# A change to a kernel

A Trainium2 kernel in raw Bass. Each change is traced through the code before it is run; then its result is given, and at the end why.

## The inputs

From the reference program:

~~~python
kernel_name = 'mk_seq_postln_d4_jaxref_r8_f5fa50'
~~~

The reference program's inputs, by name, type and shape:

~~~text
L0_attn_data: float32 [4, 1024, 128]
L0_attn_W1: float32 [1, 128]
L0_attn_b1: float32 [128]
L0_attn_W2: float32 [256, 128]
L0_ffn_w1: float32 [512, 128]
L0_ffn_b1: float32 [512]
L0_ffn_w2: float32 [128, 512]
L0_ffn_b2: float32 [128]
L1_attn_Wq: float32 [128, 1024]
L1_attn_bq: float32 [1024]
L1_attn_Wk: float32 [128, 1024]
L1_attn_bk: float32 [1024]
L1_attn_Wv: float32 [128, 1024]
L1_attn_bv: float32 [1024]
L1_attn_Wo: float32 [1024, 128]
L1_attn_bo: float32 [128]
L1_ffn_W_fc: float32 [512, 128]
L1_ffn_ln_w: float32 [512]
L1_ffn_ln_b: float32 [512]
L1_ffn_W_proj: float32 [128, 512]
L2_attn_Wq: float32 [128, 128]
L2_attn_Wk: float32 [128, 128]
L2_attn_Wv: float32 [128, 128]
L2_attn_Wo: float32 [128, 128]
L2_attn_Wf1: float32 [128, 8]
L2_attn_Wf2: float32 [8, 128]
L2_attn_Wg1: float32 [128, 8]
L2_attn_Wg2: float32 [8, 128]
L2_attn_norm_weight: float32 [128]
L2_ffn_W1: float32 [4, 128, 512]
L2_ffn_b1: float32 [4, 512]
L2_ffn_W2: float32 [4, 512, 128]
L2_ffn_b2: float32 [4, 128]
L2_ffn_Wu: float32 [128, 1]
L2_ffn_bu: float32 [1]
L3_attn_W_in: float32 [256, 128]
L3_attn_W_dt: float32 [16, 128]
L3_attn_b_dt: float32 [16]
L3_attn_W_B: float32 [1024, 128]
L3_attn_W_C: float32 [1024, 128]
L3_attn_W_out: float32 [128, 128]
L3_attn_A_log: float32 [16]
L3_ffn_W_up: float32 [64, 1024]
L3_ffn_A_up: float32 [64, 64, 32]
L3_ffn_B_up: float32 [64, 64, 32]
L3_ffn_scale_up: float32 [1]
L3_ffn_bias_up: float32 [4096]
L3_ffn_W_down: float32 [64, 4096]
L3_ffn_A_down: float32 [64, 32, 64]
L3_ffn_B_down: float32 [64, 32, 64]
L3_ffn_scale_down: float32 [1]
L3_ffn_bias_down: float32 [1024]
~~~

## The kernel

This version passes the check below. Parts that the changes do not touch are left out, as marked.

~~~python
from contextlib import ExitStack
import concourse.bass as bass
from concourse import mybir
from concourse.alu_op_type import AluOpType as ALU
F32 = mybir.dt.float32
U32 = mybir.dt.uint32
ACT = mybir.ActivationFunctionType
AX = mybir.AxisListType
ds = bass.ds
P = 128
T = 4096
BATCH = 4
SEQ = T // BATCH
CH = 512
NCH = T // CH
BIG = 1.0e30
LN_EXP = "natural_log_exp_and_others"
HALF = 4
def act_wait(act, sem, value):
    act.wait_ge(sem, value)
    act.nop(nofuse=True)
def pe_wait(pe, sem, value):
    pe.wait_ge(sem, value)
    pe.nop(nofuse=True)
class Core:
    def __init__(self, nc, ctx):
        self.nc, self.ctx = nc, ctx
        self.arena = ctx.enter_context(nc.sbuf_tensor("arena", [P, 53200], F32))
        self.psum = ctx.enter_context(nc.psum_tensor("psum", [P, 8 * 512], F32))
        self.bank = [self.psum[:, 512 * i:512 * i + 512] for i in range(8)]
        self.X = self.arena[:, 0:T]
        self.Y = self.arena[:, T:2 * T]
        at = 2 * T
        self.ident = self.arena[:, at:at + P]
        self.ones = self.arena[:, at + P:at + 2 * P]
        self.mean = self.arena[:, at + 2 * P:at + 3 * P]
        self.eps5 = self.arena[:, at + 3 * P:at + 3 * P + 1]
# ... lines 38 to 49 left out
    def sem(self, name):
        return self.ctx.enter_context(self.nc.semaphore(name))
# ... lines 52 to 62 left out
    def half_way(self, eng, clears=False):
# ... lines 64 to 80 left out
class Places:
    def __init__(self, core, at):
        self.core, self.at = core, at
    def __call__(self, *shape):
        n = 1
        for d in shape:
            n *= d
        v = self.core.cut(self.at, *shape)
# ... lines 89 to 95 stand in the diff
    lv = [place(CH) for _ in range(2)]
    rs = [place(CH) for _ in range(2)]
    ps_mean, ps_var = c.bank[0:2], c.bank[2:4]
    s_mean = [c.sem(f"ln_mean{u}") for u in range(2)]
    s_xc = [c.sem(f"ln_xc{u}") for u in range(2)]
# ... lines 101 to 103 left out
    s_rs = [c.sem(f"ln_rs{u}") for u in range(2)]
    ROUNDS = NCH // 2
    def col(i, u):
        return ds(i * (2 * CH) + (u * CH - 2 * CH), CH)
    def tensor(pe, layer):
        base = ROUNDS * layer
# ... lines 110 to 116 stand in the diff
    def vector(dve, layer):
        base = ROUNDS * layer
        dve.wait_ge(*y_done(layer))
# ... lines 120 to 126 stand in the diff
            dve.wait_ge(c.s_x, i * 2 + NCH * layer)
    def scalar(act, layer):
        base = ROUNDS * layer
        act.preload_act_table_set(LN_EXP)
        with act.Fori(1, ROUNDS + 1) as i:
            for u in range(2):
                act_wait(act, s_xc[u], i + base)
                act.activation(sq[u], xc[u], ACT.Square).then_inc(s_sq[u], 1)
            for u in range(2):
                act_wait(act, s_var[u], i + base)
                act.activation(lv[u], ps_var[u][:, :], ACT.Ln, bias=c.eps5).then_inc(s_lv[u], 1)
# ... lines 138 to 141 left out
def x_ready(c, layer):
    return (c.s_x, NCH * layer) if layer else (c.s_xload, 16)
def similarity_layer(c, d, layer):
    place = Places(c, c.free_at)
# ... lines 146 to 149 left out
    sq = [place(CH) for _ in range(2)]
    mx = [place(CH) for _ in range(2)]
    sd = [place(CH) for _ in range(2)]
    rs = [place(CH) for _ in range(2)]
# ... lines 154 to 162 left out
    sp = [place(CH) for _ in range(2)]
# ... lines 164 to 166 left out
    ps_o = c.bank[6:8]
    take = c.layer_sems(layer)
    S = lambda n: take("sim_" + n)
    s_w, s_sq, s_ss, s_mx, s_sd, s_rs, s_n = S("w"), S("sq"), S("ss"), S("mx"), S("sd"), S("rs"), S("n")
    s_nt, s_sim, s_cnt, s_dg, s_z, s_zb, s_r = S("nt"), S("sim"), S("cnt"), S("dg"), S("z"), S("zb"), S("r")
    s_az, s_ez, s_lz, s_sp, s_o, s_y = S("az"), S("ez"), S("lz"), S("sp"), S("o"), S("y")
# ... lines 173 to 179 left out
    def tensor(pe):
# ... lines 181 to 186 left out
        with pe.Fori(1, BATCH + 1) as b:
            def project(h):
                pe.wait_ge(s_sp, b * 2 + (h - 1))
                pe.matmul(ps_o[h][:, :], W2a, xs[h], start=True, stop=False)
                pe.matmul(ps_o[h][:, :], W2b, sp[h], start=False, stop=True).then_inc(s_o, 1)
# ... lines 192 to 277 left out
    return dict(sync=sync, tensor=tensor, vector=vector, scalar=scalar, done=(s_y, NCH))
def binary_ffn_layer(c, d, layer):
    HC = 4
    place = Places(c, c.free_at)
# ... lines 282 to 288 left out
    ps_t = c.bank[6:8]
    ps_h = c.bank[0:4]
    ps_o = c.bank[4:6]
    take = c.layer_sems(layer)
# ... lines 293 to 299 stand in the diff
        sp.dma_start(b1, d["L0_ffn_b1"]).then_inc(s_w, 16)
        sp.dma_start(b2, d["L0_ffn_b2"]).then_inc(s_w, 16)
    def vector(dve):
        dve.wait_ge(*x_ready(c, layer))
        dve.wait_ge(s_w, 64)
        dve.tensor_reduce(al1, w1, AX.X, ALU.add, apply_absolute_value=True).then_inc(s_b, 1)
        dve.tensor_reduce(al2, w2, AX.X, ALU.add, apply_absolute_value=True).then_inc(s_b, 1)
# ... lines 307 to 359 left out
    return dict(sync=sync, tensor=tensor, vector=vector, scalar=scalar, done=(s_y, NCH))
def ternary_ffn_layer(c, d, layer):
    HC = 4
    place = Places(c, c.free_at)
# ... lines 364 to 374 left out
    sq = [place(CH) for _ in range(HC)]
    sd, rs, tmp = place(CH), place(CH), place(CH)
    ps_h = c.bank[0:4]
    ps_mu, ps_var, ps_o, ps_t = c.bank[4], c.bank[5], c.bank[6], c.bank[7]
    take = c.layer_sems(layer)
    S = lambda n: take("ter_" + n)
    s_w, s_a, s_gs, s_q, s_t, s_tc, s_h, s_g, s_mu, s_gc, s_sq, s_var, s_sd, s_o, s_rs, s_y = [S(n) for n in (
        "w", "a", "gs", "q", "t", "tc", "h", "g", "mu", "gc", "sq", "var", "sd", "o", "rs", "y")]
# ... lines 383 to 468 left out
    return dict(sync=sync, tensor=tensor, vector=vector, scalar=scalar, done=(s_y, NCH))
def expert_ffn_layer(c, d, layer):
    E, HC = 4, 4
    place = Places(c, c.free_at)
# ... lines 473 to 476 left out
    wur = place(P)
# ... lines 478 to 484 left out
    ps_o = c.bank[4:6]
    ps_u = c.bank[6]
    take = c.layer_sems(layer)
    S = lambda n: take("exp_" + n)
    s_w, s_wu, s_u, s_us, s_ui, s_we, s_h, s_r, s_o, s_ye, s_ac, s_y = [S(n) for n in (
# ... lines 490 to 498 left out
    def vector(dve):
# ... lines 500 to 502 left out
        with dve.Fori(1, NCH + 1) as i:
# ... lines 504 to 514 left out
            for e in range(E):
# ... lines 516 to 520 left out
                if e:
                    dve.tensor_tensor(acc, acc, ye[e % 2], ALU.add).then_inc(s_ac, 1)
                    dve.wait_ge(s_ac, i * (E - 1) + (e + 1 - E))
            dve.tensor_tensor(c.Y[:, ds(i * CH - CH, CH)], acc, c.X[:, ds(i * CH - CH, CH)], ALU.add).then_inc(s_y, 1)
            dve.wait_ge(s_y, i)
    def scalar(act):
        with act.Fori(1, NCH + 1) as i:
            act_wait(act, s_u, i)
            act.activation(u_, ps_u, ACT.Sigmoid, bias=bu).then_inc(s_us, 1)
            for n in range(E * HC):
                act_wait(act, s_h, i * (E * HC) + (n + 1 - E * HC))
                act.activation(h[n % 8], ps_h[n % 4], ACT.Relu, bias=b1[:, n:n + 1]).then_inc(s_r, 1)
# ... lines 533 to 540 stand in the diff
                    pe.matmul(ps_h[n % 4], w1[:, e, k * P:k * P + P], c.X[:, ds(i * CH - CH, CH)],
                              start=True, stop=True).then_inc(s_h, 1)
            def down(e):
                for k in range(HC):
                    n = e * HC + k
                    pe.wait_ge(s_r, i * (E * HC) + (n + 1 - E * HC))
                    if k == 0 and e >= 2:
                        pe.wait_ge(s_ye, i * E + (e - 1 - E))
                    mm = pe.matmul(ps_o[e % 2], w2[:, n, :], h[n % 8], start=(k == 0), stop=(k == HC - 1))
# ... lines 550 to 552 left out
                down(e)
            pe.wait_ge(s_ye, i * E)
    return dict(sync=sync, tensor=tensor, vector=vector, scalar=scalar, done=(s_y, NCH))
# ... lines 556 to 603 stand in the diff
            sp.dma_start(wqkv[:, n, :], d["L1_attn_" + w]).then_inc(s_w, 16)
            sp.dma_start(bias[32 * n:32 * n + 1, :], d["L1_attn_" + b]).then_inc(s_w, 16)
# ... lines 606 to 763 stand in the diff
    wf2, wg2 = place(P), place(P)
    wo = place(P)
    nw = place(1)
# ... lines 767 to 771 left out
    fg1 = place(CH)
    vrow = place(CH)
    kv = place(CH)
# ... lines 775 to 781 stand in the diff
    S = lambda n: take("lin_" + n)
    (s_w, s_p, s_pa, s_vr, s_vc, s_kr, s_kv, s_fr, s_st, s_qr, s_qs, s_o, s_og, s_sq, s_ms, s_sd, s_rs, s_on, s_wo,
     s_y) = [S(n) for n in ("w", "p", "pa", "vr", "vc", "kr", "kv", "fr", "st", "qr", "qs", "o", "og", "sq", "ms",
                            "sd", "rs", "on", "wo", "y")]
    HALVES = SEQ // CH
    loads = [(w[:, 0, :], "L2_attn_Wq"), (w[:, 1, :], "L2_attn_Wk"), (w[:, 2, :], "L2_attn_Wv"), (wfg1, "Wfg1"),
             (wf2[0:16, :], "Wf2_0"), (wg2[0:16, :], "Wg2_0"), (wo, "L2_attn_Wo"), (nw, "L2_attn_norm_weight"),
             (sel_k, "sel_k"), (sel_v, "sel_v"), (sel_o, "sel_o"), (head_mean, "head_mean")]
    def sync(sp):
        sp.wait_ge(*x_ready(c, layer))
# ... lines 792 to 865 left out
    def scalar(act):
        with act.Fori(1, BATCH + 1) as b:
            for hf in range(HALVES):
                n = chunk(b, hf)
                for piece, (dst, func) in enumerate([
                        (act5[:, 0, :], ACT.Silu), (act5[:, 1, :], ACT.Silu), (act5[:, 2, :], ACT.Copy),
                        (fg1[0:16, :], ACT.Copy), (act5[:, 3, :], ACT.Sigmoid), (act5[:, 4, :], ACT.Sigmoid)]):
                    act_wait(act, s_p, n * 6 + (piece + 1))
                    src = ps_p[piece % 2]
                    act.activation(dst, src[0:16, :] if piece == 3 else src, func).then_inc(s_pa, 1)
                for j in range(G):
                    m = n * G + j
                    act_wait(act, s_vr, m + 1)
                    act_wait(act, s_kv, m + 1)
                    act.activation(vrow, ps_v, ACT.Copy).then_inc(s_vc, 1)
# ... lines 881 to 889 stand in the diff
    TPB = SEQ // P
    place = Places(c, c.norm_at)
    wcat = place(272)
    wB, wC = place(H * N), place(H * N)
    wout = place(P)
    bdt, nega = place(H), place(H)
    later = place(P)
    upto = place(P)
    since = place(L)
# ... lines 899 to 906 stand in the diff
    Bk = place(H * N)
    eD = place(H * L)
    W = place(H * L)
# ... lines 910 to 915 left out
    ps_c = c.bank[0][:, 0:272]
# ... lines 917 to 927 left out
    S = lambda n: take("ssm_" + n)
# ... lines 929 to 931 left out
     s_G, s_W, s_xe, s_st, s_S, s_off, s_yd, s_y1, s_tr, s_tc, s_o, s_y, s_z, s_zero) = [S(n) for n in names]
# ... lines 933 to 940 left out
    def tile(b, r):
        return b * TPB + (r - TPB)
    def vector(dve):
# ... lines 944 to 947 left out
        with dve.Fori(1, BATCH + 1) as b:
            for r in range(TPB):
# ... lines 950 to 970 left out
                for ch in range(2):
# ... lines 972 to 976 left out
                    dve.tensor_tensor(hv(stn, PD), hv(state, PD),
                                      tot[:, ch, :].unsqueeze(2).to_broadcast([P, 8, PD]),
                                      ALU.mult).then_inc(s_S, 1)
# ... lines 980 to 985 stand in the diff
                                  sm[:, 0:16].rearrange("p (j o) -> p o j", o=2).unsqueeze(3).to_broadcast([P, 2, 8, PD]),
                                  ALU.mult).then_inc(s_y1, 1)
# ... lines 988 to 994 stand in the diff
                dve.wait_ge(s_y, n + 1)
    def gpsimd(pool):
        with pool.Fori(1, T // P + 1) as i:
            pool.wait_ge(s_A, i)
            pool.wait_ge(s_w, 16 * len(loads))
            for odd in range(2):
                pool.tensor_tensor(arow[:, 8 * odd:8 * odd + 8, :], A[:, odd::2].unsqueeze(2).to_broadcast([P, 8, L]),
# ... lines 1002 to 1007 stand in the diff
            act_wait(act, s_dt, i * 6 - 5)
            act.activation(dte, dtb, ACT.Abs).then_inc(s_dt, 1)
            act_wait(act, s_dt, i * 6 - 3)
            act.activation(dte, dte, ACT.Exp, scale=-1.0).then_inc(s_dt, 1)
            act_wait(act, s_dt, i * 6 - 2)
            act.activation(dtl, dte, ACT.Ln, bias=1.0).then_inc(s_dt, 1)
            for half in range(2):
                act_wait(act, s_BT, i * 2 + (half - 1))
                act.activation(BT[:, half * 512:half * 512 + 512], ps_BT[:, half * 512:half * 512 + 512],
                               ACT.Copy).then_inc(s_bc, 1)
            for half in range(2):
                act_wait(act, s_CT, i * 2 + (half - 1))
                act.activation(CT[:, half * 512:half * 512 + 512], ps_CT[:, half * 512:half * 512 + 512],
                               ACT.Copy).then_inc(s_cc, 1)
            act_wait(act, s_sm, i)
            act.activation(sm, ps_s, ACT.Exp).then_inc(s_se, 1)
            for odd in range(2):
                half_p = slice(64 * odd, 64 * odd + 64)
                act.activation(tot[half_p, :, :], ps_tot[half_p, :, :, odd], ACT.Exp).then_inc(s_se, 1)
            for half in range(2):
                act_wait(act, s_Bk, i * 2 + (half - 1))
                act.activation(Bk[:, half * 512:half * 512 + 512], ps_Bk[:, half * 512:half * 512 + 512],
                               ACT.Copy).then_inc(s_kc, 1)
            for half in range(2):
# ... lines 1032 to 1038 stand in the diff
        pe.wait_ge(s_w, 16 * len(loads))
        with pe.Fori(1, T // P + 1) as i:
            pe_wait(pe, s_xt, i)
            pe.matmul(ps_c, xt, wcat, start=True, stop=True).then_inc(s_c, 1)
            for dst, wgt, s in ((ps_BT, wB, s_BT), (ps_CT, wC, s_CT)):
                for half in range(2):
                    for j in range(half * 4, half * 4 + 4):
# ... lines 1046 to 1065 left out
            for h in range(H):
                rows = slice(64 * (h % 2), 64 * (h % 2) + 64)
                for ch in range(2):
                    at = (h // 2) * P + ch * L
# ... lines 1070 to 1075 left out
            for ch in range(2):
                rows = slice(64 * ch, 64 * ch + 64)
# ... lines 1078 to 1082 left out
            for ch in range(2):
                if ch:
                    pe_wait(pe, s_S, i * 4 - 2)
                for h in range(H):
                    rows = slice(64 * (h % 2), 64 * (h % 2) + 64)
                    at = (h // 2) * P + ch * L
# ... lines 1089 to 1092 left out
            for ch in range(2):
                rows = slice(64 * ch, 64 * ch + 64)
# ... lines 1095 to 1103 left out
    return dict(sync=sync, tensor=tensor, vector=vector, scalar=scalar, gpsimd=gpsimd, done=(s_y, T // P))
def kron_experts_layer(c, d, layer):
    E, R, F = 64, 32, 64
    NS = T // 8
    NT = NS // P
    GS = 4
    PAIRS = P // GS // 2
    place = Places(c, c.free_at)
# ... lines 1112 to 1127 left out
    row = place(2 * P).bitcast(U32)
# ... lines 1129 to 1139 left out
    S = lambda n: take("kron_" + n)
# ... lines 1141 to 1143 left out
     s_hg, s_d1, s_td, s_d2, s_yd, s_y, s_yb, s_hz) = [S(n) for n in names]
# ... lines 1145 to 1169 left out
        for table, rows in ((upB, R), (upA, R), (dnB, F), (dnA, F)):
# ... lines 1171 to 1325 left out
    return dict(sync=sync, tensor=tensor, vector=vector, scalar=scalar, done=(s_y, 4 * NT + 1))
def layouts(np, a):
# ... lines 1328 to 1354 left out
    group, row = np.arange(8).reshape(1, 8, 1), np.arange(P).reshape(1, 1, P)
# ... lines 1356 to 1367 left out
    same = f[:, None] // 64 == f[None, :] // 64
# ... lines 1369 to 1384 left out
def build(nc, d, out, layers, start=0):
    with ExitStack() as ctx:
        c = Core(nc, ctx)
# ... lines 1388 to 1394 stand in the diff
            sp.dma_start(c.X, d["xT"]).then_inc(c.s_xload, 16)
            for layer, part in enumerate(plan):
                if layer == HALF:
                    c.half_way(sp)
                if "sync" in part:
                    part["sync"](sp)
            sp.wait_ge(*x_ready(c, len(plan)))
            sp.dma_start(out, c.X).then_inc(c.s_out, 16)
            sp.wait_ge(c.s_out, 16)
        @block.gpsimd
        def _(pool):
            pool.memset(c.ident, 0.0).then_inc(c.s_const, 1)
            pool.wait_ge(c.s_const, 1)
            pool.affine_select(out=c.ident, in_=c.ident, compare_op=ALU.not_equal, fill=1.0, base=0,
                               pattern=[[-1, P]], channel_multiplier=1).then_inc(c.s_ident, 1)
# ... lines 1410 to 1435 left out
        def _(pe):
            pe.wait_ge(c.s_ones, 3)
            pe.wait_ge(c.s_ident, 1)
            for layer, part in enumerate(plan):
                if layer == HALF:
                    c.half_way(pe)
                part["tensor"](pe)
                ln_tensor(pe, layer)
LAYERS = [similarity_layer, binary_ffn_layer, outer_attention_layer, ternary_ffn_layer,
          linear_attention_layer, expert_ffn_layer, state_space_layer, kron_experts_layer]
def kernel(**inputs):
    import numpy as np
    import concourse.bacc as _bacc
    from concourse.bass_utils import run_bass_kernel_spmd as _run
    nc = _bacc.Bacc("TRN2", target_bir_lowering=False, num_devices=1)
    lay = layouts(np, inputs)
# ... lines 1452 to 1460 left out
~~~

## The check

Each version is built for the chip and then run in the instruction-level simulator with its race detector on. The run must end, and the outputs must be finite and agree with the reference within bounds. A version can fail by a data race, a semaphore race, a deadlock, NaN or inf, wrong values, a read of memory that it has not written, or a refusal by the build. The simulator fills memory that was never written with NaN and refuses most reads of bytes that still belong to an earlier tile.

## Change 1, to the kernel above

~~~diff
--- before.py
+++ after.py
@@ -89,7 +89,7 @@
         self.at += n
         assert self.at <= 53200, self.at
         return v
-def layer_norm(c, y_done):
+def layer_norm(c, y_done, y_of):
     place = Places(c, c.norm_at)
     xc = [place(CH) for _ in range(2)]
     sq = [place(CH) for _ in range(2)]
@@ -110,7 +110,7 @@
         pe.wait_ge(*y_done(layer))
         with pe.Fori(1, ROUNDS + 1) as i:
             for u in range(2):
-                pe.matmul(ps_mean[u][:, :], c.mean, c.Y[:, col(i, u)], start=True, stop=True).then_inc(s_mean[u], 1)
+                pe.matmul(ps_mean[u][:, :], c.mean, y_of(layer)[:, col(i, u)], start=True, stop=True).then_inc(s_mean[u], 1)
             for u in range(2):
                 pe.wait_ge(s_sq[u], i + base)
                 pe.matmul(ps_var[u][:, :], c.mean, sq[u], start=True, stop=True).then_inc(s_var[u], 1)
@@ -120,7 +120,7 @@
         with dve.Fori(1, ROUNDS + 1) as i:
             for u in range(2):
                 dve.wait_ge(s_mean[u], i + base)
-                dve.tensor_tensor(xc[u], c.Y[:, col(i, u)], ps_mean[u][:, :], ALU.subtract).then_inc(s_xc[u], 1)
+                dve.tensor_tensor(xc[u], y_of(layer)[:, col(i, u)], ps_mean[u][:, :], ALU.subtract).then_inc(s_xc[u], 1)
             for u in range(2):
                 dve.wait_ge(s_rs[u], i + base)
                 dve.tensor_tensor(c.X[:, col(i, u)], xc[u], rs[u], ALU.mult).then_inc(c.s_x, 1)
@@ -293,7 +293,6 @@
     S = lambda n: take("bin_" + n)
     s_w, s_sg, s_b, s_t, s_tc, s_h, s_g, s_o, s_y = [S(n) for n in ("w", "sg", "b", "t", "tc", "h", "g", "o", "y")]
     def sync(sp):
-        sp.wait_ge(*x_ready(c, layer - 1 if layer else 0))
         sp.wait_ge(*x_ready(c, layer))
         sp.dma_start(w1, d["L0_ffn_w1"].rearrange("(c p) d -> p c d", p=P)).then_inc(s_w, 16)
         sp.dma_start(w2, d["L0_ffn_w2"]).then_inc(s_w, 16)
@@ -533,8 +532,7 @@
     def tensor(pe):
         pe.wait_ge(s_wu, 1)
         with pe.Fori(1, NCH + 1) as i:
-            if True:
-                pe.matmul(ps_u, wur, c.X[:, ds(i * CH - CH, CH)], start=True, stop=True).then_inc(s_u, 1)
+            pe.matmul(ps_u, wur, c.X[:, ds(i * CH - CH, CH)], start=True, stop=True).then_inc(s_u, 1)
             def up(e):
                 for k in range(HC):
                     n = e * HC + k
@@ -556,48 +554,71 @@
 def outer_attention_layer(c, d, layer):
     H, C, Q = 16, 64, 8
     HC = H * C
-    NB = C // Q
     NT = T // P
-    order = list(range(NB - 1, -1, -1))
-    width = [Q * (b + 1) for b in range(NB)]
+    ORDER = [7, 5, 3, 1, 6, 4, 2, 0]
+    NB = len(ORDER)
+    LONG = (0, 4)
+    BY_ROWS = 8
+    width = [Q * (b + 1) for b in ORDER]
+    SLOT = [0, 2, 3, 4, 1, 2, 3, 4]
+    FREE = [4, 5, 6, 7, 8, 9, 10, 11]
     place = Places(c, c.norm_at)
-    slots = [place(H * Q * width[NB - 1 - s]) for s in range(4)]
+    early = Places(c, T)
+    slots = [place(H * Q * max(width[k] for k in range(NB) if SLOT[k] == s)) for s in range(5)]
     wqkv = place(3, HC)
     wo = place(HC // P, P)
     bias = place(HC)
     kqv = [place(3, HC) for _ in range(2)]
-    cmax = [place(HC) for _ in range(2)]
-    cmin = place(HC)
+    nmax = [place(HC) for _ in range(2)]
+    kmin = place(HC)
+    attT = kmin.rearrange("p (a b) -> p a b", b=P)
     xt = [place(P) for _ in range(2)]
-    den = place(HC)
-    attT = place(HC // P, P)
-    resets = place(HC)
+    den = [place(HC) for _ in range(2)]
     bo = place(1)
+    own = {s: early(H * Q * Q) for s in (2, 3, 4)}
+    resets = early(HC)
     rmax = resets[:, 0:HC // 2].bitcast(mybir.dt.bfloat16)
     rmin = resets[:, HC // 2:HC].bitcast(mybir.dt.bfloat16)
-    ps_p = c.bank[0:2]
-    ps_n = c.psum[:, 2 * 512:4 * 512]
-    ps_t = c.psum[:, 4 * 512:6 * 512]
+    ps_p = c.bank[0:2] + c.bank[6:8]
+    ps_n = c.bank[2:4]
+    ps_d = c.bank[4:6]
+    ps_t = c.psum[:, 6 * 512:8 * 512]
     ps_o = c.bank[6][:, 0:P]
     take = c.layer_sems(layer)
     S = lambda n: take("att_" + n)
-    (s_w, s_rst, s_xt, s_pj, s_kqv, s_cm, s_m, s_s, s_sub, s_e, s_d, s_pv, s_r, s_rd, s_at, s_tr, s_trc, s_wo, s_y,
-     s_mx, s_ld) = [S(n) for n in ("w", "rst", "xt", "pj", "kqv", "cm", "m", "s", "sub", "e", "d", "pv", "r", "rd", "at",
-                             "tr", "trc", "wo", "y", "mx", "ld")]
+    (s_w, s_rst, s_xt, s_pj, s_kqv, s_cm, s_mx, s_nm, s_s, s_sub, s_e, s_d, s_pv, s_pvp, s_r, s_ds, s_ld, s_rd, s_at,
+     s_tr, s_trc, s_wo, s_y, s_own) = [S(n) for n in (
+         "w", "rst", "xt", "pj", "kqv", "cm", "mx", "nm", "s", "sub", "e", "d", "pv", "pvp", "r", "ds", "ld", "rd", "at",
+         "tr", "trc", "wo", "y", "own")]
     K_, Q_, V_ = 0, 1, 2
-    SLOTS = 4
+    SUMS = {}
+    for k in [k for k in range(NB) if k not in LONG]:
+        SUMS[k] = max(SUMS.values(), default=0) + (2 if ORDER[k] else 1)
+    PV = max(SUMS.values())
     def scores(k):
-        w = width[order[k]]
-        return slots[k % SLOTS][:, 0:H * Q * w].rearrange("p (h q k) -> p h q k", h=H, q=Q)
+        w = width[k]
+        return slots[SLOT[k]][:, 0:H * Q * w].rearrange("p (h q k) -> p h q k", h=H, q=Q)
+    def mixed(v, k):
+        return v[:, BY_ROWS:H] if k in LONG else v
+    def own_keys(k):
+        return own[SLOT[k]].rearrange("p (h q k) -> p h q k", h=H, q=Q)
     def heads(v):
         return v.rearrange("p (h c) -> p h c", h=H)
     def over_keys(v, k):
-        b, w = order[k], width[order[k]]
-        return heads(v)[:, :, b * Q:b * Q + Q].unsqueeze(3).to_broadcast([P, H, Q, w])
-    def over_queries(v, k):
-        return heads(v)[:, :, 0:width[order[k]]].unsqueeze(2).to_broadcast([P, H, Q, width[order[k]]])
-    def tile(i, u):
-        return i * 2 + (u - 2)
+        b = ORDER[k]
+        return heads(v)[:, :, b * Q:b * Q + Q].unsqueeze(3).to_broadcast([P, H, Q, width[k]])
+    def over_queries(v, k, lo, hi):
+        return heads(v)[:, :, lo:hi].unsqueeze(2).to_broadcast([P, H, Q, hi - lo])
+    def half_of(v, f):
+        return v.rearrange("p (h b f q) -> p h b f q", h=H, b=4, f=2)[:, :, :, 1 - f, :]
+    def half_bank(bank):
+        return bank.rearrange("p (b h q) -> p h b q", b=4, h=H)
+    def tiles(eng, one):
+        one(0, 0, True, False)
+        with eng.Fori(1, NT // 2) as i:
+            one(i * 2 - 1, 1, False, False)
+            one(i * 2, 0, False, False)
+        one(NT - 1, 1, False, True)
     def sync(sp):
         sp.wait_ge(*x_ready(c, layer))
         for n, (w, b) in enumerate((("Wk", "bk"), ("Wq", "bq"), ("Wv", "bv"))):
@@ -606,158 +627,264 @@
         sp.dma_start(wo, d["L1_attn_Wo"].rearrange("(c p) n -> p c n", p=P)).then_inc(s_w, 16)
         sp.dma_start(bo, d["L1_attn_bo"]).then_inc(s_w, 16)
     def vector(dve):
+        def row_maxima(n, u):
+            dve.wait_ge(s_kqv, n * 6 + 4)
+            dve.tensor_tensor_scan(nmax[u], rmax, kqv[u][:, K_, :], -BIG, ALU.add, ALU.max).then_inc(s_cm, 1)
+            dve.tensor_tensor_scan(kmin, rmin, kqv[u][:, K_, :], BIG, ALU.add, ALU.min).then_inc(s_cm, 1)
+            dve.wait_ge(s_cm, n * 2 + 2)
+            for v in (nmax[u], kmin):
+                dve.scalar_tensor_tensor(v, v, -1.0, kqv[u][:, Q_, :], ALU.mult, ALU.mult).then_inc(s_mx, 1)
+            dve.wait_ge(s_mx, n * 2 + 2)
+            dve.tensor_tensor(nmax[u], nmax[u], kmin, ALU.min).then_inc(s_nm, 1)
+        def finish_sums(n, u, f):
+            dve.wait_ge(s_r, n * NB + (NB + 4 * f + 4))
+            at, add = half_of(den[u], f), half_bank(ps_d[f])
+            if f:
+                dve.tensor_copy(at[:, :, 0, :], add[:, :, 0, :]).then_inc(s_ds, 1)
+            dve.tensor_tensor(at[:, :, f:4, :], at[:, :, f:4, :], add[:, :, f:4, :], ALU.add).then_inc(s_ds, 1)
+        def finish_half(n, u, f):
+            dve.wait_ge(s_rd, n * 2 + (f + 1))
+            dve.tensor_tensor(half_of(den[u], f), half_of(den[u], f), half_bank(ps_n[f]), ALU.mult).then_inc(s_at, 1)
+        def take_output(n):
+            dve.wait_ge(s_wo, n + 1)
+            col = ds(n * P, P)
+            dve.scalar_tensor_tensor(c.X[:, col], ps_o, bo, c.X[:, col], ALU.add, ALU.add).then_inc(s_y, 1)
+        def tile(n, u, first, last):
+            def subtract(k):
+                dve.wait_ge(s_s, n * NB + (k + 1))
+                s = mixed(scores(k), k)
+                dve.tensor_tensor(s, s, mixed(over_keys(nmax[u], k), k), ALU.add).then_inc(s_sub, 1)
+            def add_exp(k):
+                b = ORDER[k]
+                dve.wait_ge(s_e, n * NB + (k + 1))
+                dve.tensor_reduce(heads(den[u])[:, :, b * Q:b * Q + Q], scores(k)[:, :, :, 0:width[k] - Q], AX.X,
+                                  ALU.add).then_inc(s_d, 1)
+            def weigh(k):
+                b, w = ORDER[k], width[k]
+                v = kqv[u][:, V_, :]
+                if b:
+                    add_exp(k)
+                else:
+                    dve.wait_ge(s_e, n * NB + (k + 1))
+                dve.tensor_tensor(own_keys(k), scores(k)[:, :, :, w - Q:w], over_queries(v, k, w - Q, w),
+                                  ALU.mult).then_inc(s_pv, 1)
+                if b:
+                    dve.wait_ge(s_d, n * (NB - 1) + (k + 1))
+                    before = scores(k)[:, :, :, 0:w - Q]
+                    dve.tensor_tensor(before, before, over_queries(v, k, 0, w - Q), ALU.mult).then_inc(s_pv, 1)
+            if not last:
+                dve.tensor_copy(xt[1 - u], c.X[:, ds(n * P + P, P)]).then_inc(s_xt, 1)
+            if first:
+                row_maxima(0, 0)
+            dve.wait_ge(s_nm, n + 1)
+            subtract(0)
+            subtract(1)
+            subtract(2)
+            add_exp(0)
+            weigh(1)
+            if not first:
+                finish_sums(n - 1, 1 - u, 1)
+            subtract(3)
+            weigh(2)
+            if not first:
+                finish_half(n - 1, 1 - u, 1)
+            weigh(3)
+            if not last:
+                row_maxima(n + 1, 1 - u)
+            subtract(4)
+            subtract(5)
+            subtract(6)
+            add_exp(4)
+            weigh(5)
+            finish_sums(n, u, 0)
+            weigh(6)
+            finish_half(n, u, 0)
+            subtract(7)
+            weigh(7)
+            if not first:
+                take_output(n - 1)
         dve.wait_ge(*x_ready(c, layer))
-        dve.memset(resets[:, :], 0.0).then_inc(s_rst, 1)
+        dve.memset(resets, 0.0).then_inc(s_rst, 1)
         dve.wait_ge(s_rst, 1)
-        dve.memset(rmax.rearrange("p (h c) -> p h c", h=H)[:, :, 0:1], -BIG).then_inc(s_rst, 1)
-        dve.memset(rmin.rearrange("p (h c) -> p h c", h=H)[:, :, 0:1], BIG).then_inc(s_rst, 1)
+        dve.memset(heads(rmax)[:, :, 0:1], -BIG).then_inc(s_rst, 1)
+        dve.memset(heads(rmin)[:, :, 0:1], BIG).then_inc(s_rst, 1)
         dve.tensor_copy(xt[0], c.X[:, 0:P]).then_inc(s_xt, 1)
         dve.wait_ge(s_rst, 3)
-        running(dve, 0, 0)
-        with dve.Fori(1, NT // 2) as i:
-            vector_pair(dve, i, False)
-        vector_pair(dve, NT // 2, True)
-    def running(dve, n, u):
-        dve.wait_ge(s_kqv, n * 6 + 2)
-        dve.tensor_tensor_scan(cmax[u], rmax, kqv[u][:, K_, :], -BIG, ALU.add, ALU.max).then_inc(s_cm, 1)
-        dve.tensor_tensor_scan(cmin, rmin, kqv[u][:, K_, :], BIG, ALU.add, ALU.min).then_inc(s_cm, 1)
-    def take_output(dve, i, u):
-        dve.wait_ge(s_wo, tile(i, u) + 1)
-        col = ds(tile(i, u) * P, P)
-        dve.scalar_tensor_tensor(c.Y[:, col], ps_o, bo, c.X[:, col], ALU.add, ALU.add).then_inc(s_y, 1)
-    def vector_pair(dve, i, last):
-        for u in range(2):
-            n = tile(i, u)
-            v = kqv[u][:, V_, :]
-            if not (last and u):
-                dve.tensor_copy(xt[1 - u], c.X[:, ds(n * P + P, P)]).then_inc(s_xt, 1)
+        tiles(dve, tile)
+        finish_sums(NT - 1, 1, 1)
+        finish_half(NT - 1, 1, 1)
+        take_output(NT - 1)
+    def gpsimd(pool):
+        def tile(n, u, first, last):
+            def score(k):
+                pool.wait_ge(s_r, n * NB + FREE[k])
+                pool.tensor_tensor(mixed(scores(k), k), mixed(over_keys(kqv[u][:, Q_, :], k), k),
+                                   mixed(over_queries(kqv[u][:, K_, :], k, 0, width[k]), k), ALU.mult).then_inc(s_s, 1)
             def weigh(k):
-                b = order[k]
-                dve.wait_ge(s_e, n * NB + (k + 1))
-                dve.tensor_reduce(heads(den)[:, :, b * Q:b * Q + Q], scores(k), AX.X, ALU.add).then_inc(s_d, 1)
-                if k == 0:
-                    dve.wait_ge(s_kqv, n * 6 + 6)
-                dve.wait_ge(s_d, n * NB + (k + 1))
-                dve.tensor_tensor(scores(k), scores(k), over_queries(v, k), ALU.mult).then_inc(s_pv, 1)
-            for k in range(NB):
-                if k == 0:
-                    dve.wait_ge(s_m, n * 2 + 2)
-                    dve.tensor_tensor(cmax[u], cmax[u], cmin, ALU.max).then_inc(s_mx, 1)
-                    dve.wait_ge(s_mx, n + 1)
-                dve.wait_ge(s_s, n * (2 * NB) + (2 * k + 2))
-                dve.tensor_tensor(scores(k), scores(k), over_keys(cmax[u], k), ALU.subtract).then_inc(s_sub, 1)
-                if k == 1 and u == 1:
-                    take_output(dve, i, 0)
-                if k:
-                    weigh(k - 1)
-                if k == 5 and not (last and u):
-                    running(dve, n + 1, 1 - u)
-            weigh(NB - 1)
-            dve.wait_ge(s_rd, n + 1)
-            dve.wait_ge(s_r, SLOTS + n * NB + NB)
-            dve.tensor_tensor(den.rearrange("p (h b q) -> p h b q", h=H, b=NB),
-                              den.rearrange("p (h b q) -> p h b q", h=H, b=NB),
-                              ps_n.rearrange("p (b h q) -> p h b q", b=NB, h=H), ALU.mult).then_inc(s_at, 1)
-            dve.wait_ge(s_tr, n * 2 + 2)
-        take_output(dve, i, 1)
-        dve.wait_ge(s_y, i * 2)
-    def gpsimd(pool):
-        def tile_scores(i, u):
-            n = tile(i, u)
-            q, k_ = kqv[u][:, Q_, :], kqv[u][:, K_, :]
+                w, v = width[k], kqv[u][:, V_, :]
+                pool.wait_ge(s_d, n * (NB - 1) + (k + 1))
+                before = scores(k)[:, :, :, 0:w - Q]
+                pool.tensor_tensor(before, before, over_queries(v, k, 0, w - Q), ALU.mult).then_inc(s_pvp, 1)
+            def weigh_own(n, u, k):
+                w, v = width[k], kqv[u][:, V_, :]
+                pool.wait_ge(s_own, n * len(LONG) + (3 + k // 4))
+                own_k = scores(k)[:, :, :, w - Q:w]
+                pool.tensor_tensor(own_k, own_k, over_queries(v, k, w - Q, w), ALU.mult).then_inc(s_pvp, 1)
             pool.wait_ge(s_kqv, n * 6 + 4)
-            pool.wait_ge(s_cm, n * 2 + 2)
-            pool.tensor_tensor(cmax[u], q, cmax[u], ALU.mult).then_inc(s_m, 1)
-            pool.tensor_tensor(cmin, q, cmin, ALU.mult).then_inc(s_m, 1)
-            for k in range(NB):
-                b, w = order[k], width[order[k]]
-                pool.wait_ge(s_r, n * NB + (k + 1))
-                pool.tensor_tensor(scores(k), over_keys(q, k), over_queries(k_, k), ALU.mult).then_inc(s_s, 1)
-                diag = scores(k)[:, :, :, w - Q:w]
-                pool.wait_ge(s_s, n * (2 * NB) + (2 * k + 1))
-                pool.nop(nofuse=True)
-                pool.affine_select(out=diag, in_=diag, compare_op=ALU.is_ge, fill=-BIG, base=0,
-                                   pattern=[[0, H], [1, Q], [-1, Q]], channel_multiplier=0).then_inc(s_s, 1)
-        with pool.Fori(1, NT // 2 + 1) as i:
-            for u in range(2):
-                tile_scores(i, u)
+            score(0)
+            score(1)
+            score(2)
+            if not first:
+                weigh_own(n - 1, 1 - u, 4)
+            score(3)
+            score(4)
+            weigh(0)
+            score(5)
+            score(6)
+            weigh_own(n, u, 0)
+            score(7)
+            weigh(4)
+            if last:
+                weigh_own(n, u, 4)
+        pool.wait_ge(*x_ready(c, layer))
+        for k in LONG:
+            pool.memset(scores(k)[:, 0:BY_ROWS, :, width[k] - Q:width[k]], 0.0).then_inc(s_own, 1)
+        tiles(pool, tile)
     def scalar(act):
-        def copies(n, u):
-            for piece in range(6):
+        def copies(n, u, lo=0, hi=6):
+            for piece in range(lo, hi):
                 act_wait(act, s_pj, n * 6 + (piece + 1))
                 part, half = piece // 2, piece % 2
-                act.activation(kqv[u][:, part, half * 512:half * 512 + 512], ps_p[half], ACT.Copy,
+                act.activation(kqv[u][:, part, half * 512:half * 512 + 512], ps_p[piece % 4], ACT.Copy,
                                scale=C ** -0.5 if part == Q_ else 1.0).then_inc(s_kqv, 1)
+        def invert(n, u, f):
+            act_wait(act, s_ds, n * 3 + (2 * f + 1))
+            act.activation(half_of(den[u], f), half_of(den[u], f), ACT.Ln).then_inc(s_ld, 1)
+            act_wait(act, s_ld, n * 2 + (f + 1))
+            act.activation(half_of(den[u], f), half_of(den[u], f), ACT.Exp, scale=-1.0).then_inc(s_rd, 1)
+        def take_transposed(n):
+            act_wait(act, s_tr, n * 2 + 2)
+            act.activation(attT.rearrange("p a b -> p (a b)"), ps_t, ACT.Copy).then_inc(s_trc, 1)
+        def tile(n, u, first, last):
+            def rows(k):
+                b = ORDER[k]
+                q, k_, p = kqv[u][:, Q_, :], kqv[u][:, K_, :], scores(k)
+                if k == 0:
+                    act_wait(act, s_nm, n + 1)
+                act_wait(act, s_r, n * NB + FREE[k])
+                for h in range(BY_ROWS):
+                    for j in range(Q):
+                        row = h * C + b * Q + j
+                        keys = b * Q + j + 1
+                        act.activation(p[:, h, j, 0:keys], k_[:, h * C:h * C + keys], ACT.Exp,
+                                       scale=q[:, row:row + 1], bias=nmax[u][:, row:row + 1])
+            def exp(k):
+                act_wait(act, s_sub, n * NB + (k + 1))
+                act.activation(mixed(scores(k), k), mixed(scores(k), k), ACT.Exp).then_inc(s_e, 1)
+            rows(0)
+            exp(0)
+            if not last:
+                copies(n + 1, 1 - u, 0, 4)
+            exp(1)
+            if not last:
+                copies(n + 1, 1 - u, 4, 6)
+            exp(2)
+            if not first:
+                invert(n - 1, 1 - u, 1)
+            exp(3)
+            rows(4)
+            exp(4)
+            exp(5)
+            if not first:
+                if not last:
+                    act_wait(act, s_nm, n + 2)
+                take_transposed(n - 1)
+            exp(6)
+            invert(n, u, 0)
+            exp(7)
         act.preload_act_table_set(LN_EXP)
-        for piece in range(6):
-            act.wait_ge(s_pj, piece + 1)
-            part, half = piece // 2, piece % 2
-            act.activation(kqv[0][:, part, half * 512:half * 512 + 512], ps_p[half], ACT.Copy,
-                           scale=C ** -0.5 if part == Q_ else 1.0).then_inc(s_kqv, 1)
-        def pair(i, last):
-            for u in range(2):
-                n = tile(i, u)
-                for k in range(NB):
-                    act_wait(act, s_sub, n * NB + (k + 1))
-                    act.activation(scores(k), scores(k), ACT.Exp).then_inc(s_e, 1)
-                    if k == 3 and not (last and u):
-                        copies(n + 1, 1 - u)
-                act_wait(act, s_d, n * NB + NB)
-                act.activation(den, den, ACT.Ln).then_inc(s_ld, 1)
-                act_wait(act, s_ld, n + 1)
-                act.activation(den, den, ACT.Exp, scale=-1.0).then_inc(s_rd, 1)
-                for half in range(2):
-                    act_wait(act, s_tr, n * 2 + (half + 1))
-                    act.activation(attT.rearrange("p a b -> p (a b)")[:, half * 512:half * 512 + 512],
-                                   ps_t[:, half * 512:half * 512 + 512], ACT.Copy).then_inc(s_trc, 1)
-        with act.Fori(1, NT // 2) as i:
-            pair(i, False)
-        pair(NT // 2, True)
+        act.wait_ge(s_own, 2)
+        copies(0, 0)
+        tiles(act, tile)
+        invert(NT - 1, 1, 1)
+        take_transposed(NT - 1)
     def tensor(pe):
-        pe.wait_ge(s_w, 128)
-        pe.sem_inc(s_r, SLOTS)
-        def project(n, u):
+        def project(n, u, behind):
             pe.wait_ge(s_xt, n + 1)
             for piece in range(6):
                 part, half = piece // 2, piece % 2
-                if piece >= 2:
+                if piece < 2 and behind >= 1:
                     pe.wait_ge(s_kqv, n * 6 + (piece - 1))
+                if piece == 2 and behind >= 2:
+                    pe.wait_ge(s_y, n - 1)
+                if piece >= 4:
+                    pe.wait_ge(s_kqv, n * 6 + (piece - 3))
                 rows = slice(32 * part, 32 * part + 1)
-                pe.matmul(ps_p[half], c.ones[rows, :], bias[rows, half * 512:half * 512 + 512], start=True, stop=False)
-                pe.matmul(ps_p[half], xt[u], wqkv[:, part, half * 512:half * 512 + 512],
+                pe.matmul(ps_p[piece % 4], c.ones[rows, :], bias[rows, half * 512:half * 512 + 512], start=True, stop=False)
+                pe.matmul(ps_p[piece % 4], xt[u], wqkv[:, part, half * 512:half * 512 + 512],
                           start=False, stop=True).then_inc(s_pj, 1)
-        project(0, 0)
-        def pair(i, last):
-            for u in range(2):
-                n = tile(i, u)
-                for k in range(NB):
-                    b, w = order[k], width[order[k]]
-                    pe.wait_ge(s_pv, n * NB + (k + 1))
-                    v = scores(k).rearrange("p h q k -> p (h q) k")
-                    for key in range(w):
-                        mm = pe.matmul(ps_n[:, b * P:b * P + P], c.ident, v[:, :, key],
-                                       start=(key == 0), stop=(key == w - 1))
-                    mm.then_inc(s_r, 1)
-                    if k == 2 and not (last and u):
-                        project(n + 1, 1 - u)
-                pe.wait_ge(s_at, n + 1)
-                for half in range(2):
-                    for j in range(half * 4, half * 4 + 4):
-                        mm = pe.transpose(ps_t[:, j * P:j * P + P], den[:, j * P:j * P + P], c.ident)
+        def transpose(n, u):
+            pe.wait_ge(s_at, n * 2 + 2)
+            pe.wait_ge(s_y, n + 1)
+            for j in range(HC // P):
+                mm = pe.transpose(ps_t[:, j * P:j * P + P], den[u][:, j * P:j * P + P], c.ident)
+                if j % 4 == 3:
                     mm.then_inc(s_tr, 1)
-                for half in range(2):
-                    pe.wait_ge(s_trc, n * 2 + (half + 1))
-                    for j in range(half * 4, half * 4 + 4):
-                        mm = pe.matmul(ps_o, wo[:, j, :], attT[:, j, :], start=(j == 0), stop=(j == 7))
-                mm.then_inc(s_wo, 1)
-            pe.wait_ge(s_y, i * 2)
-        with pe.Fori(1, NT // 2) as i:
-            pair(i, False)
-        pair(NT // 2, True)
-    return dict(sync=sync, tensor=tensor, vector=vector, scalar=scalar, gpsimd=gpsimd, done=(s_y, NT))
+        def output(n):
+            pe.wait_ge(s_trc, n + 1)
+            for j in range(HC // P):
+                mm = pe.matmul(ps_o, wo[:, j, :], attT[:, j, :], start=(j == 0), stop=(j == HC // P - 1))
+            mm.then_inc(s_wo, 1)
+        def tile(n, u, first, last):
+            def own_sums(bank, k, v, more):
+                at = bank[:, (ORDER[k] // 2) * P:(ORDER[k] // 2) * P + P].rearrange("p (h q) -> p h q", h=H)
+                for j in range(Q):
+                    mm = pe.matmul(at[:, :, j:Q], c.ident, v[:, :, j:Q, j], start=(j == 0 and not more),
+                                   stop=(j == Q - 1))
+                return mm
+            def sums(k):
+                b, w, f = ORDER[k], width[k], k // 4
+                if k in LONG:
+                    pe.wait_ge(s_e, n * NB + (k + 1))
+                    own_sums(ps_d[f], k, scores(k)[:, :, :, w - Q:w], False).then_inc(s_own, 1)
+                    pe.wait_ge(s_pvp, n * 4 + (2 * f + 1))
+                else:
+                    pe.wait_ge(s_pv, n * PV + SUMS[k])
+                    own_sums(ps_d[f], k, scores(k)[:, :, :, w - Q:w], False)
+                v = scores(k).rearrange("p h q k -> p (h q) k")
+                for key in range(w - Q):
+                    pe.matmul(ps_n[f][:, (b // 2) * P:(b // 2) * P + P], c.ident, v[:, :, key],
+                              start=(key == 0), stop=False)
+                if k in LONG:
+                    pe.wait_ge(s_pvp, n * 4 + (2 * f + 2))
+                own_v = scores(k)[:, :, :, w - Q:w] if k in LONG else own_keys(k)
+                own_sums(ps_n[f], k, own_v, b > 0).then_inc(s_r, 1)
+            if not first:
+                pe.wait_ge(s_at, n * 2 - 1)
+            if not last:
+                project(n + 1, 1 - u, 1 if first else 2)
+            for k in (1, 2, 3, 0):
+                sums(k)
+            if not first:
+                if not last:
+                    pe.wait_ge(s_kqv, n * 6 + 10)
+                transpose(n - 1, 1 - u)
+            sums(5)
+            if not first:
+                output(n - 1)
+            sums(6)
+            sums(7)
+            sums(4)
+        pe.wait_ge(s_w, 128)
+        pe.sem_inc(s_r, NB)
+        pe.sem_inc(s_y, 1)
+        project(0, 0, 0)
+        tiles(pe, tile)
+        transpose(NT - 1, 1)
+        output(NT - 1)
+    return dict(sync=sync, tensor=tensor, vector=vector, scalar=scalar, gpsimd=gpsimd, result=c.X, done=(s_y, NT + 1))
 def linear_attention_layer(c, d, layer):
     G = 8
-    D = 8
     place = Places(c, c.free_at)
     w = place(3, P)
     wfg1 = place(P)
@@ -775,7 +902,7 @@
     st0 = place(G, CH)
     st1 = [place(CH) for _ in range(2)]
     qs = [place(CH) for _ in range(2)]
-    og, sq, sd, rs, on = place(CH), place(CH), place(CH), place(CH), place(CH)
+    og, sq, lv, rs, on = place(CH), place(CH), place(CH), place(CH), place(CH)
     ps_p = c.bank[0:2]
     ps_v, ps_k, ps_f, ps_q, ps_o, ps_w = c.bank[2:8]
     take = c.layer_sems(layer)
@@ -881,9 +1008,9 @@
                 act_wait(act, s_og, n + 2)
                 act.activation(sq, og, ACT.Square).then_inc(s_sq, 1)
                 act_wait(act, s_ms, n + 1)
-                act.activation(sd, ps_w, ACT.Ln, bias=c.eps5).then_inc(s_sd, 1)
+                act.activation(lv, ps_w, ACT.Ln, bias=c.eps5).then_inc(s_sd, 1)
                 act_wait(act, s_sd, n + 1)
-                act.activation(rs, sd, ACT.Exp, scale=-0.5).then_inc(s_rs, 1)
+                act.activation(rs, lv, ACT.Exp, scale=-0.5).then_inc(s_rs, 1)
     return dict(sync=sync, tensor=tensor, vector=vector, scalar=scalar, done=(s_y, NCH))
 def state_space_layer(c, d, layer):
     H, N, L, PD = 16, 64, 64, 8
@@ -899,8 +1026,7 @@
     hide = place(H * L)
     xt = place(P)
     dtb, dta, dte, dtl, dt, A = [place(H) for _ in range(6)]
-    zs = place(P)
-    xin = place(P)
+    ze, zs = place(P), place(P)
     Xd, Xe = place(P), place(P)
     arow = place(H, L)
     BT, CT = place(H * N), place(H * N)
@@ -980,6 +1106,8 @@
                     dve.wait_ge(s_S, n * 4 + (2 * ch + 1))
                     dve.tensor_tensor(state, stn, ps_st[:, ch, :], ALU.add).then_inc(s_S, 1)
                     dve.wait_ge(s_S, n * 4 + (2 * ch + 2))
+                dve.wait_ge(s_z, n * 4 + 3)
+                dve.tensor_tensor(zs, ps_c[:, P:2 * P], ze, ALU.mult).then_inc(s_z, 1)
                 dve.wait_ge(s_yd, n + 1)
                 dve.tensor_tensor(yo.rearrange("p (j o q) -> p o j q", o=2, q=PD),
                                   ps_off.rearrange("p o (j q) -> p o j q", q=PD),
@@ -988,7 +1116,7 @@
                 dve.wait_ge(s_y1, n * 3 + 1)
                 dve.tensor_tensor(yo, yo, ps_y, ALU.add).then_inc(s_y1, 1)
                 dve.wait_ge(s_y1, n * 3 + 2)
-                dve.wait_ge(s_z, n + 1)
+                dve.wait_ge(s_z, n * 4 + 4)
                 dve.tensor_tensor(ys, yo, zs, ALU.mult).then_inc(s_y1, 1)
                 dve.wait_ge(s_o, n + 1)
                 dve.tensor_tensor(c.Y[:, ds(n * P, P)], ps_out, xt, ALU.add).then_inc(s_y, 1)
@@ -1002,6 +1130,7 @@
                                    since.unsqueeze(1).to_broadcast([P, 8, L]), ALU.mult).then_inc(s_ar, 1)
     def scalar(act):
         act.wait_ge(s_w, 16 * len(loads))
+        act.preload_act_table_set(LN_EXP)
         act.activation(nega, nega, ACT.Exp).then_inc(s_al, 1)
         with act.Fori(1, T // P + 1) as i:
             n = i - 1
@@ -1032,7 +1161,11 @@
                 act_wait(act, s_D, i * 2 + (half - 1))
                 act.activation(eD[:, half * 512:half * 512 + 512], ps_BT[:, half * 512:half * 512 + 512],
                                ACT.Exp).then_inc(s_eD, 1)
-            act.activation(zs, ps_c[:, P:2 * P], ACT.Silu).then_inc(s_z, 1)
+            act.activation(ze, ps_c[:, P:2 * P], ACT.Exp, scale=-1.0).then_inc(s_z, 1)
+            act_wait(act, s_z, i * 4 - 3)
+            act.activation(ze, ze, ACT.Ln, bias=1.0).then_inc(s_z, 1)
+            act_wait(act, s_z, i * 4 - 2)
+            act.activation(ze, ze, ACT.Exp, scale=-1.0).then_inc(s_z, 1)
             act_wait(act, s_tr, i)
             act.activation(yT, ps_T, ACT.Copy).then_inc(s_tc, 1)
     def tensor(pe):
@@ -1388,7 +1521,9 @@
         plan = [make(c, d, n) for n, make in enumerate(layers)]
         def y_done(layer):
             return plan[layer]["done"]
-        ln_tensor, ln_vector, ln_scalar = layer_norm(c, y_done)
+        def y_of(layer):
+            return plan[layer].get("result", c.Y)
+        ln_tensor, ln_vector, ln_scalar = layer_norm(c, y_done, y_of)
         block = ctx.enter_context(nc.Block())
         @block.sync
         def _(sp):
~~~

### Trace

1. Hunks in diff order.
- `layer_norm` takes `y_of`; the PE and DVE reads of `c.Y` become `y_of(layer)`.
- `binary_ffn_layer` loses a wait on an earlier `x_ready`; the expert layer loses `if True:`.
- `outer_attention_layer` is rewritten: five score slots, `own`/`resets` in Y's bytes, `attT` aliasing `kmin`, two `den`, banks 0,1,6,7 for projection, 2,3 for `ps_n`, 4,5 for `ps_d`, 6-7 for `ps_t`/`ps_o`; new semaphores `nm, pvp, ds, own`; result in `c.X`.
- Linear attention renames `sd` to `lv` and drops `D`.
- State space replaces Silu by Exp/Ln/Exp plus a DVE multiply; `ze` takes the place of `xin`; `s_z` counts four per tile.
- `build` adds `y_of`.

2. In-place norm. Layer 2 makes `y_of` equal `c.X`. DVE writes `c.X[:, col]` only after `s_rs`, which follows `s_xc`, which follows `s_mean`, so both readers of that chunk have finished. Other chunks are disjoint columns. The removed binary wait is followed by a wait on the same count or a later one.

3. Space. New slot widths are 64, 56, 48, 32, 16 = 216, times 128 = 27648 words. The other places are 3072+1024+1024+6144+2048+1024+256+2048+1 = 16641; total 44289. The old sum is 26624+17665 = 44289, the same, so the top is unmoved. `early` takes 3*1024+1024 = 4096 words from T, exactly Y. Pool and DVE both wait `x_ready` before touching those bytes or the slots.

4. Slot reuse. `s_r` starts at 8 and PE sums in order 1,2,3,0,5,6,7,4. For tile n, `FREE[0]=4` needs four sums of tile n-1, ending with k=0; 5, 6, 7 need sums 5, 6, 7; 8 needs k=4. `FREE` 9, 10, 11 need sums 1, 2, 3 of the same tile, which share slots 2, 3, 4 with k=5, 6, 7. Each matches the last reader, and `own[slot]` follows the same chain through `s_e`.

5. DVE counters. `SUMS` is {1:2, 2:4, 3:6, 5:8, 6:10, 7:11}; DVE weighs 1,2,3,5,6,7 with two increments each and one for k=7, so 11 per tile fits. `s_d` is incremented for k=0..6 in order, seven per tile. `s_ds` is one for f=0 and two for f=1; `invert` waits 3n+1 and 3n+3. At n=30, f=1 that is 93, the total after 31 tiles.

6. Pool counters. `s_pvp` runs weigh(0), own(0), weigh(4), own(4): 4n+1 to 4n+4, as PE waits. `s_own` is 2 from the memsets, then 2n+3 and 2n+4. Could PE supply one of the first two? ACT waits `s_own` at 2 before producing anything PE consumes, so no.

7. Are unmasked future keys summed? `affine_select` is gone, but `own_sums` writes `at[:, :, j:Q]` from `v[:, :, j:Q, j]`, so key j reaches queries j and later only. `add_exp` stops at `width[k] - Q`. For heads 0-7 of k=0 and 4, `rows` fills keys 0..b*8+j each tile, and the rest of the diagonal stays at the memset zero after in-place products. No unwritten byte is read.

8. Accumulation. The Trainium skill's PSUM page says a `first_mm` matmul clears bits over the whole bank and leaves data. In `ps_n[0]`, groups 1,2,3,0 run one after another, each opening over all 128 columns of its block; none is open when the next starts. For k=7 no earlier key exists, and `more` is False, so j=0 opens it. Even blocks are picked by `1 - f` for f=1, agreeing with `ORDER` 6,4,2,0.

9. Banks 6 and 7 have three uses. In tile n, `project(n+1)` piece 2 waits `s_y >= n`: PE's own 1 plus outputs through n-2, the last one issued. `transpose(n-1)` waits `s_kqv >= 6n+10`, pieces 0-3 of tile n+1 copied, and `s_y >= n`. `output(n-1)` waits `s_trc`. Tile 1: `s_y >= 1` is PE's own; no output exists. In the last tile nothing is projected, and earlier copies were waited for.

10. Banks 2-5. PE enters tile n after `s_at >= 2n-1`, so DVE has read `ps_d[0]` and `ps_n[0]` of n-1; `transpose` waits 2n before sums(5) writes banks 3 and 5. Bank 0 piece 4 waits for the copy of piece 0.

11. Does `attT` over `kmin` collide? In tile n, ACT waits `s_nm >= n+2`, so row_maxima(n+1) has finished with `kmin`, before `take_transposed(n-1)`. DVE's next scan in tile n+1 follows `take_output(n-1)`, which waits `s_wo >= n`. Tile 31 has no next scan, so the skipped wait costs nothing.

12. `kqv[1-u]` rewrite. K and Q copies for n+1 follow exp(7) of n-1, hence every pool score. The slow V reader is pool `weigh_own(n-1, 4)`; PE's sums(4) of n-1 waits `s_pvp >= 4n` before it projects n+1, so the copies cannot precede that read. `nmax[1-u]` is rewritten after ACT's `rows(4)` of n-1, ordered by later `s_e`. `den[1-u]` is rewritten in tile n+1, after the transpose.

13. Circular wait? sums(4) of n-1 needs pool own(4) after score(2) of tile n, which needs only six sums of n-1. score(3) and score(4) come after. exp(6) stands behind `take_transposed(n-1)`, needing sums 1,2,3,0 and finish_half(n-1,1); DVE issues that before weigh(3). finish_half(n,0) needs `invert(n,0)` after exp(6), whose `subtract(6)` is earlier. The chain progresses; the last tile issues own(4) itself.

14. State space. ACT raises `s_z` to 4n+1..4n+3; DVE waits 4n+3, multiplies, reaches 4n+4. ACT's next tile follows `s_tr`, which follows `ys` and `zs`, so counts do not mix. The next `ps_c` matmul follows `s_xt`, issued after the last read of `xt`. Whether left-out lines name `xin` is not shown. `ze` is written before each read.

15. No fault stands on the printed lines. The riskiest new access is the `attT`/`kmin` sharing, closed by `act_wait(act, s_nm, n + 2)` and the `s_wo` wait in `take_output`. The expectation is a pass, with residual risk in overlapping strided halves of `den` and unseen lines.

Verdict before the run: it passes the check (chance of passing: 85 in 100).

### Result

The version passed the check.

## Why change 1 passed

A near version failed with a data race:

~~~text
PsumBankConflict: PSUM bank conflict (core 0): PE WRITE(psum) and the earlier PE WRITE(psum) both use PSUM bank 0, partitions 0-31, and nothing orders them: the earlier instruction is PE instruction #9 and engine PE is only synchronized with PE instructions through #4. PSUM collision: two Tensor Engine matmuls from different row tiles (stationary operands at SBUF partitions 64 and 0, tiling mode 32x128) write the same PSUM bank quadrant (partitions 0-127 and 0-127) without ordering. The PE array runs different row tiles of one tiling mode concurrently; on trn2 this is NRT error 1004 (PSUM_COLLISION) at 4 or more fp32 columns per matmul and silently wrong sums at 1-2 columns.
[cut]
~~~

From that version to this one (the hunks that bear on the fault; 22 others are left out):

~~~diff
--- before.py
+++ after.py
@@ -802,9 +810,11 @@
         take_transposed(NT - 1)
     def tensor(pe):
-        def project(n, u, first):
+        def project(n, u, behind):
             pe.wait_ge(s_xt, n + 1)
             for piece in range(6):
                 part, half = piece // 2, piece % 2
-                if piece == 2 and not first:
+                if piece < 2 and behind >= 1:
+                    pe.wait_ge(s_kqv, n * 6 + (piece - 1))
+                if piece == 2 and behind >= 2:
                     pe.wait_ge(s_y, n - 1)
                 if piece >= 4:
@@ -846,26 +856,28 @@
                     pe.matmul(ps_n[f][:, (b // 2) * P:(b // 2) * P + P], c.ident, v[:, :, key],
                               start=(key == 0), stop=False)
-                if k in ROWS:
+                if k in LONG:
                     pe.wait_ge(s_pvp, n * 4 + (2 * f + 2))
-                own_v = scores(k)[:, :, :, w - Q:w] if k in ROWS else own_keys(k)
+                own_v = scores(k)[:, :, :, w - Q:w] if k in LONG else own_keys(k)
                 own_sums(ps_n[f], k, own_v, b > 0).then_inc(s_r, 1)
             if not first:
                 pe.wait_ge(s_at, n * 2 - 1)
             if not last:
-                project(n + 1, 1 - u, first)
+                project(n + 1, 1 - u, 1 if first else 2)
             for k in (1, 2, 3, 0):
                 sums(k)
             if not first:
+                if not last:
+                    pe.wait_ge(s_kqv, n * 6 + 10)
                 transpose(n - 1, 1 - u)
             sums(5)
+            if not first:
+                output(n - 1)
             sums(6)
             sums(7)
-            if not first:
-                output(n - 1)
             sums(4)
         pe.wait_ge(s_w, 128)
         pe.sem_inc(s_r, NB)
         pe.sem_inc(s_y, 1)
-        project(0, 0, True)
+        project(0, 0, 0)
         tiles(pe, tile)
         transpose(NT - 1, 1)
~~~

The place most easily broken is `project`, which cycles six pieces over four banks. Its bias matmul `pe.matmul(ps_p[piece % 4], c.ones[rows, :], ...)` has K=1, with row tiles at partitions 0, 32 and 64. Piece 0 (partition 0) and piece 4 (partition 64) share bank 0; pieces 1 and 5 share bank 1.

The deciding rule is in the Trainium skill's PSUM page and in the message: different row tiles of one tiling mode must not write one PSUM bank quadrant at once.

Inside one call, `piece >= 4` waits on the copy of the earlier piece. Between calls, the new `if piece < 2 and behind >= 1: pe.wait_ge(s_kqv, n * 6 + (piece - 1))` does it: project(1) waits 5 for piece 0 and 6 for piece 1, so pieces 4 and 5 of project(0) have been copied.

The near version lacks that wait, and its first tile skips the `s_at` wait. Counting two matmuls per piece from 1, #9 is piece 4's bias matmul of project(0). Piece 5's wait of 2 reaches piece 1, whose last matmul is #4. The pair is likely #9 and piece 0 of project(1).

The kernel before the change projected after sums of k=2, behind `dve.wait_ge(s_kqv, n * 6 + 6)`. In later tiles `s_at >= 2n-1` already covers it.

The trace in hindsight. The trace missed the main risk. Step 10 covers only piece 4 against piece 0 of the same call ("Bank 0 piece 4 waits for the copy of piece 0"). It never tests piece 0 of the next call against piece 4 of the previous one, and no step mentions row tiles. Step 15 instead names `attT`/`kmin` as riskiest.

Steps 4, 5, 6, 9 and 11 recount correctly, and their counters support the pass. Step 14 rests partly on left-out lines: the `s_xt` increment and any use of `xin`. The result settles those doubts and the one about strided halves of `den` for the simulator only; chip behaviour is not run.

To carry over. When matmuls with a short contraction start at different SBUF partitions and rotate over PSUM banks, check each bank's last writer in one call against its first writer in the next call, above all in the first trip, where a steady-state wait is skipped.
